# A change to a kernel

A Trainium2 kernel in raw Bass. Each change is traced through the code before it is run; then its result is given, and at the end why.

## The inputs

The reference program's inputs, by name, type and shape:

~~~text
x: float32 [3125, 256]
src: int32 [50000]
dst: int32 [50000]
edge_attr_16: float32 [50000, 16]
edge_type_3: int32 [50000]
node_type_6: int32 [3125]
L0_gnn_Wk: float32 [6, 256, 256]
L0_gnn_bk: float32 [6, 256]
L0_gnn_Wq: float32 [6, 256, 256]
L0_gnn_bq: float32 [6, 256]
L0_gnn_Wv: float32 [6, 256, 256]
L0_gnn_bv: float32 [6, 256]
L0_gnn_relation_pri: float32 [3, 8]
L0_gnn_Wa: float32 [3, 32, 32]
L0_gnn_Wm: float32 [3, 32, 32]
L0_gnn_ln_g: float32 [256]
L0_gnn_ln_b: float32 [256]
L0_mix_Wqkv: float32 [768, 256]
L0_mix_ln1_g: float32 [256]
L0_mix_ln1_b: float32 [256]
L0_mix_W1: float32 [256, 256]
L0_mix_b1: float32 [256]
L0_mix_W2: float32 [256, 256]
L0_mix_b2: float32 [256]
L0_mix_ln2_g: float32 [256]
L0_mix_ln2_b: float32 [256]
L0_ffn_attention_mask: float32 [8, 1, 1, 128]
L0_ffn_wr: float32 [256, 1]
L0_ffn_br: float32 [1]
L0_ffn_w1: float32 [256, 1024]
L0_ffn_b1: float32 [1024]
L0_ffn_w2: float32 [1024, 256]
L0_ffn_b2: float32 [256]
~~~

## The kernel

This version passes the check below. Parts that the changes do not touch are left out, as marked.

~~~python
from contextlib import ExitStack
import numpy as np
import concourse.bass as bass
import concourse.mybir as mybir
F32 = mybir.dt.float32
I32 = mybir.dt.int32
BF16 = mybir.dt.bfloat16
ALU = mybir.AluOpType
ACT = mybir.ActivationFunctionType
AX = mybir.AxisListType.X
RMAX = bass.bass_isa.ReduceOp.max
ds = bass.ds
P = 128
N, D = 3125, 256
C = D // P
H, DK = 8, 32
NTY, ETY = 6, 3
TH = ETY * H
NT = -(-N // P)
NP = NT * P
LAST = N - (NT - 1) * P
NS = (N + NTY * (P - 1)) // P
# ... lines 23 to 32 left out
KW = WN * ETY
# ... lines 34 to 51 left out
BITS, ROUNDS = 4, 8
# ... lines 53 to 55 left out
def build(nc, a, out):
    def scratch(name, shape, dt=F32):
        return nc.dram_tensor(name, shape, dt, kind="Internal").ap()
    kv_d = scratch("kv_scratch", (NP + NS * P, 2 * D))
    q_d = scratch("q_scratch", (NP + NS * P, ETY * D))
# ... lines 61 to 64 left out
    perm_d = scratch("perm_scratch", (NS * P, 1), I32)
    v_d = scratch("edge_v_scratch", (NB, P, BT * D))
    x_d = a["x"]
    q_rows = q_d.rearrange("n (t d) -> (n t) d", d=D)
    with ExitStack() as ctx:
# ... lines 70 to 88 left out
        ident = sb("ident", [P, P])
        identb = sb("identb", [P, P], BF16)
        ones = sb("ones", [P, P])
        wqT = sb("wqT", [P, C, D])
        w1T = sb("w1T", [P, C, D])
        w2T = sb("w2T", [P, C, D])
        vec_names = ["L0_gnn_ln_g", "L0_gnn_ln_b", "L0_mix_ln2_g", "L0_mix_ln2_b", "L0_mix_b2", "L0_ffn_b2"]
        vecs = {n: sb("v_" + n, [P, D]) for n in vec_names}
# ... lines 97 to 103 left out
        bd_m = sb("bd_m", [P, ETY, P])
        iota_n = sb("iota_n", [P, 1])
        nhalf = sb("nhalf", [P, NT])
        kvd = sb("kvd", [P, C, 132])
# ... lines 108 to 111 left out
        mask3 = sb("mask3", [P, ET, ETY], BF16)
# ... lines 113 to 128 left out
        bd_a = big.take(C, ETY, P)
# ... lines 130 to 145 left out
        slot_i = big.take(NS).bitcast(I32)
        slot_j = big.take(NS)
# ... lines 148 to 163 left out
        slot_ty = big.take(NS)
        slot_tyi = big.take(NS).bitcast(I32)
        from_i = big.take(NS).bitcast(I32)
        to_i = big.take(NS).bitcast(I32)
# ... lines 168 to 176 left out
        xgT = edge.take(2, D)
        wq = edge.take(2, C * D)
        qT = edge.take(2, C * P)
        mix_end = big.at
        big.reset(mix_at)
        qmin = big.take(2, D)
        qexp = big.take(2, D)
        qf = big.take(2, D)
        tx = big.take(2, D)
        xh = big.take(2, D)
        x1T = big.take(3, D)
        hT = big.take(2, D)
        assert big.at <= rel_end
        big.reset(xs_at)
        x2m = big.take(2, D)
# ... lines 192 to 196 left out
        tab_kv = edge.take(2, 2 * D)
        tab_q = edge.take(2, ETY * D)
# ... lines 199 to 235 left out
        selT = edge.take(C, ETY, P)
# ... lines 237 to 251 left out
        stg = [big.take(C, ETY, UN * RW) for _ in range(2)]
        keep = big.take(2, UN // CG, D)
        fsp = big.take(C, ETY, NG)
# ... lines 255 to 260 left out
        heads, tails, total = wqT, w1T, w2T
# ... lines 262 to 280 left out
        psum = ctx.enter_context(nc.psum_tensor("ps", [P, 8 * 512], F32))
        ps = [psum[:, i * 512:(i + 1) * 512] for i in range(8)]
# ... lines 283 to 298 left out
        class Tile:
            def __init__(self, i, k, n):
                self.i, self.k, self.n, self.t = i, k, n, 2 * i + k
            def at(self, d):
                j = self.k + d
                v = Tile(self.i + j // 2, j % 2, self.n)
                return None if isinstance(v.t, int) and not 0 <= v.t < self.n else v
        def over(eng, n, body, first=1, more=0, ahead=1):
            for t in range(2 * first):
                body(Tile(t // 2, t % 2, n))
            end = (n - ahead) // 2
            with eng.Fori(first, end) as i:
                body(Tile(i, 0, n))
                body(Tile(i, 1, n))
            for t in range(2 * end, n + more):
                body(Tile(t // 2, t % 2, n))
        def flat(n, body, more=0):
            for t in range(n + more):
                body(Tile(t // 2, t % 2, n))
        def seen(eng, event, tile, unit=1):
            if tile is not None:
                eng.wait_ge(event[tile.k], unit * (tile.i + 1))
        def seen_all(eng, event, n, unit=1):
            seen(eng, event, Tile((n - 1) // 2, (n - 1) % 2, n), unit)
            seen(eng, event, Tile((n - 2) // 2, (n - 2) % 2, n), unit)
# ... lines 324 to 343 left out
        def window_marks(c, dve, dist_t, in_t):
            c(dve.scalar_tensor_tensor(in_t, dist_t, 0.0, valid[:, :], ALU.is_ge, ALU.mult))
            c(dve.scalar_tensor_tensor(in_t, dist_t, float(WN), in_t, ALU.is_lt, ALU.mult))
            c(dve.scalar_tensor_tensor(dist_t, dist_t, float(ETY), typf[:, :], ALU.mult, ALU.add))
            c(dve.scalar_tensor_tensor(dist_t, dist_t, 1.0, in_t, ALU.add, ALU.mult))
            c(dve.tensor_scalar(keyb[:, :], dist_t, -1.0, None, ALU.add))
        def type_marks(c, dve, in_t, tmp):
            for t in range(ETY):
# ... lines 352 to 371 left out
        g_in, g_T, g_Tc, g_w, g_kv, g_kvc, g_q, g_qc, g_qp, g_qpc, g_kvout, g_qout = (
            pair(n) for n in ("g_rows", "g_T", "g_Tc", "g_weights", "g_kv", "g_kvc", "g_q", "g_qc", "g_qp", "g_qpc",
                              "g_kv_stored", "g_q_stored"))
        m_q, m_min, m_exp, m_kf, m_t, m_tx, m_r1, m_rs, m_xh, m_T, m_x1, m_h, m_g, m_y, m_c, m_r2, m_out, m_st = (
            pair(n) for n in ("mix_q", "mix_min", "mix_exp", "mix_kf", "mix_t", "mix_tx", "mix_rstd_1", "mix_shift", "mix_xh",
                              "mix_turned", "mix_x1", "mix_h", "mix_gelu", "mix_y", "mix_stats_2", "mix_rstd_2", "mix_out",
# ... lines 378 to 380 left out
        with nc.Block() as block:
            @block.sync
            def _(sp):
# ... lines 384 to 405 left out
                sp.dma_start(perm_d.rearrange("(j p) o -> j (p o)", p=P), perm_i[0:NS, :]).then_inc(s_pinit, 16)
                qkv = a["mix_WqkvT"].rearrange("(c p) o -> p c o", p=P)
                sp.dma_start(wkvT, qkv[:, :, D:3 * D]).then_inc(s_vec, 16)
                sp.dma_start(wqT[:, :, :], qkv[:, :, 0:D]).then_inc(s_vec, 16)
# ... lines 410 to 427 left out
                for n in vec_names:
                    spread(vecs[n][:, :], a[n].rearrange("(r d) -> r d", r=1), D)
# ... lines 430 to 435 left out
                sp.dma_start(w1T[:, :, :], a["mix_W1T"].rearrange("(c p) o -> p c o", p=P)).then_inc(s_vec, 16)
# ... lines 437 to 443 left out
                for t in range(ETY):
                    sp.dma_start(q_d[N:NP, t * D:(t + 1) * D], rows[LAST:P, NT - 1, :]).then_inc(s_xnst, 16)
# ... lines 446 to 452 left out
                sp.dma_start(perm_i[0:NS, :], perm_d.rearrange("(j p) o -> j (p o)", p=P)).then_inc(s_pback, 16)
# ... lines 454 to 457 left out
                flat(NT, keep_mix)
                seen_all(sp, m_st, NT, 16)
                sp.wait_ge(s_colst, 16 * 5)
                sp.wait_ge(s_xnst, 16 * (5 + ETY))
            @block.gpsimd
            def _(pool):
                c = Chain(pool, pc)
                pool.memset(raw[:, 0:2, ERAW - 1, :], 0)
                pool.memset(raw[:, 2, ERAW - 1, :], ETY)
# ... lines 467 to 470 left out
                c(pool.memset(ident[:, :], 0.0))
                c(pool.affine_select(out=ident[:, :], in_=ident[:, :], compare_op=ALU.not_equal, fill=1.0, base=0,
# ... lines 473 to 477 left out
                c(pool.iota(slot_i, pattern=[[1, NS]], base=0, channel_multiplier=0))
                c(pool.iota(node_i, pattern=[[P, NT]], base=0, channel_multiplier=1))
                pool.tensor_copy(slot_j, slot_i)
                pool.tensor_copy(identb[:, :], ident[:, :])
# ... lines 482 to 496 left out
                for t in range(NT):
                    n = P if t < NT - 1 else LAST
                    pool.indirect_dma_start(perm_d[:, :], bass.IndirectOffsetOnAxis(ap=pos_i[0:n, t:t + 1], axis=0),
# ... lines 500 to 506 left out
                pool.wait_ge(s_perm, 1)
                pool.wait_ge(s_xnst, 16 * (5 + ETY))
                def load(t):
                    if t is None:
                        return
                    seen(pool, g_T, t.at(-2))
# ... lines 513 to 534 stand in the diff
                        return
                    seen(pool, ready, t)
# ... lines 537 to 546 stand in the diff
                    if t is None:
                        return
                    seen(act, T_ps, t.at(-2))
                    seen(act, xn_done, t)
                    settle(act)
                    act.activation(xs[:, ds(t.k, 1), :], rows[:, ds(t.t, 1), :], ACT.Copy).then_inc(xs_done[t.k], 1)
                def front(t):
                    if t is None:
# ... lines 555 to 558 left out
                    act.activation(cols[:, :, ds(t.t * P, P)], chunks(ps[t.k][:, 0:D]), ACT.Copy).then_inc(cols_done[t.k], 1)
                def body(t):
                    front(t.at(1))
                    fixed(t.at(2))
                    seen(act, acc_done, t.at(-2))
                    seen(act, k_ps, t)
                    act.activation(vf[t.k][:, :, 0:P], chunks(ps[4 + t.k][:, 0:D]), ACT.Copy).then_inc(v_done[t.k], 1)
                    seen(act, kf_done, t.at(-2))
                    seen(act, min_done, t)
                    act.activation(kexp[:, t.k, :], kmin[:, t.k, :], ACT.Exp).then_inc(exp_done[t.k], 1)
                act.wait_ge(s_zero, 1)
                fixed(Tile(0, 0, NT))
                fixed(Tile(0, 1, NT))
                front(Tile(0, 0, NT))
                over(act, NT, body, ahead=2)
                def turn_in(t):
                    if t is None:
                        return
                    seen(act, g_q, t.at(-2))
                    seen(act, g_T, t)
                    act.activation(xgT[:, t.k, :], ps[0][:, 0:D], ACT.Copy).then_inc(g_Tc[t.k], 1)
                def weights(t):
                    if t is None:
                        return
                    ty = act.value_load(slot_tyi[0:1, t.t:t.t + 1], min_val=0, max_val=NTY - 1)
                    seen(act, g_q, t.at(-2))
                    settle(act)
                    act.activation(wq[:, t.k, :].rearrange("p (c o) -> p c o", c=C),
                                   wall[:, ds(ty, 1), :, 2 * D:3 * D].rearrange("p a c o -> p (a c) o"), ACT.Copy
                                   ).then_inc(g_w[t.k], 1)
                def q_out(t):
                    if t is None:
                        return
                    seen(act, g_qout, t.at(-2), 16)
# ... lines 593 to 612 stand in the diff
                    seen(act, m_rs, t)
                    seen(act, m_T, t.at(-2))
                    act.activation(xh[:, t.k, :], tx[:, t.k, :], ACT.Identity, bias=nmr[:, t.k:t.k + 1],
                                   scale=rss[:, t.k, 0:1]).then_inc(m_xh[t.k], 1)
                def elu(t):
                    if t is None:
# ... lines 619 to 625 stand in the diff
                def affine(t):
                    if t is None:
                        return
# ... lines 629 to 635 stand in the diff
                    if t is None:
                        return
# ... lines 638 to 652 stand in the diff
                pe.wait_ge(s_tyf, 1)
                pe.transpose(ps[7][:, 0:NT], typ_t[0:NT, :], ident[0:NT, 0:NT]).then_inc(s_tyT, 1)
                pe.wait_ge(s_isty, 1)
                marked = is_ty.rearrange("p y t -> p (y t)")
                pe.matmul(ps[7][:, 0:NTY * NT], tri, marked, start=True, stop=True)
                pe.matmul(ps[7][:, 256:256 + NTY * NT], ones[:, :], marked, start=True, stop=True).then_inc(s_tysum, 1)
                pe.wait_ge(s_rawf, 1)
                for j in range(3):
                    for b in range(ERAW):
                        r = min(P, ET - b * P)
                        ins = pe.transpose(ps[j][:, b * P:b * P + r], rawf[0:r, j, b * P:(b + 1) * P], ident[0:r, 0:r])
# ... lines 664 to 671 left out
                def front(t):
                    if t is None:
# ... lines 674 to 676 left out
                    for ch in range(C):
                        ins = pe.transpose(ps[t.k][:, ch * P:(ch + 1) * P], xs[:, t.k, ch * P:(ch + 1) * P], ident[:, :])
                    ins.then_inc(T_ps[t.k], 1)
                def back(t, n=P):
                    if t is None:
# ... lines 682 to 688 left out
                def body(t):
                    front(t.at(1))
                    back(t.at(-2))
                    seen(pe, xT_done, t)
                    seen(pe, kf_done, t.at(-2))
                    seen(pe, v_done, t.at(-2))
                    for j in range(2):
                        for ch in range(C):
                            ins = pe.matmul(ps[2 + 2 * j + t.k][:, 0:D], xT_s[:, t.k, ch * P:(ch + 1) * P],
                                            wkvT[:, ch, j * D:(1 + j) * D], start=(ch == 0), stop=(ch == C - 1))
                    ins.then_inc(k_ps[t.k], 1)
                front(Tile(0, 0, NT))
                over(pe, NT, body)
                back(Tile((NT - 2) // 2, 1, NT))
                back(Tile((NT - 1) // 2, 0, NT), LAST)
                pe.matmul(ps[6][:, 0:2 * 129], zero[:, 0:P], zero[:, 0:2 * 129], start=False, stop=True).then_inc(s_closed, 1)
                pe.wait_ge(s_permf, 1)
                pe.transpose(ps[7][:, 0:NS], perm_f[0:NS, :], ident[0:NS, 0:NS]).then_inc(s_permT, 1)
                pe.wait_ge(s_perm, 1)
                pe.wait_ge(s_kvd, 1)
                pe.wait_ge(s_w, 48)
                pe.wait_ge(s_pri, 1)
# ... lines 711 to 717 stand in the diff
                    ins.then_inc(g_T[t.k], 1)
# ... lines 719 to 771 stand in the diff
                    if t is None:
                        return
                    seen(pe, m_x1, t)
# ... lines 775 to 781 stand in the diff
                    if t is None:
# ... lines 783 to 811 stand in the diff
                dve.memset(bd_a, 0.0)
                dve.memset(bd_m[:, :, :], 0.0).then_inc(s_bdz, 1)
                dve.wait_ge(s_types, 32)
                dve.wait_ge(s_const, 1)
                dve.tensor_copy(typ_t[0:NT, :], typ_i[0:NT, :]).then_inc(s_tyf, 1)
# ... lines 817 to 871 left out
                dve.tensor_scalar(base_q[:, :], base0, float(ETY), None, ALU.mult)
# ... lines 873 to 890 left out
                def front(t):
                    if t is None:
                        return
                    row = rows[:, ds(t.t, 1), :]
                    dve.tensor_scalar(row, row, mv_all[:, ds(t.t, 1), 0:1].rearrange("p a b -> p (a b)"),
                                      rstd_all[:, ds(t.t, 1)], ALU.subtract, ALU.mult).then_inc(xn_done[t.k], 1)
                def back(t):
                    if t is None:
# ... lines 899 to 903 left out
                def body(t):
                    front(t.at(2))
                    back(t.at(-1))
                    seen(dve, k_ps, t)
                    seen(dve, exp_done, t.at(-2))
                    dve.tensor_scalar(kmin[:, t.k, :], ps[2 + t.k][:, 0:D], 0.0, None, ALU.min).then_inc(min_done[t.k], 1)
                front(Tile(0, 0, NT))
                front(Tile(0, 1, NT))
                over(dve, NT, body, ahead=2)
                back(Tile((NT - 1) // 2, 0, NT))
# ... lines 914 to 916 left out
                dve.tensor_copy(perm_f[0:NS, :], perm_i[0:NS, :]).then_inc(s_permf, 1)
                dve.wait_ge(s_closed, 1)
                for ch in range(C):
                    c(dve.tensor_tensor(kvd[:, ch, 0:P], ps[6][:, ch * 129:ch * 129 + P], hmask[:, 0:P], ALU.mult))
                    c(dve.tensor_copy(zero[:, ch:ch + 1], ps[6][:, ch * 129 + P:ch * 129 + P + 1]))
                    c(dve.tensor_scalar(kvd[:, ch, P:P + 4], hmask[:, P:P + 4], zero[:, ch:ch + 1], None, ALU.mult))
                dve.wait_ge(s_permT, 1)
                c(dve.tensor_copy(to_i, ps[7][:, 0:NS]))
                c(dve.tensor_scalar(from_i, ps[7][:, 0:NS], float(N - 1), None, ALU.min))
                dve.wait_ge(s_vec, 16 * N_VEC)
                dve.wait_ge(s_bd, 16 * (P // DK) * (C + 1))
                c(dve.tensor_tensor(vecs["L0_mix_ln2_b"][:, :], vecs["L0_mix_ln2_b"][:, :], vecs["L0_gnn_ln_b"][:, :], ALU.add))
                c(dve.tensor_scalar(pri[:, :], pri[:, :], float(1.0 / np.sqrt(DK).astype(np.float32)), None, ALU.mult))
                for ch in range(C):
                    m = bd_a[:, ch, :, :].rearrange("p t (h d) -> p t h d", d=DK)
                    ins = dve.tensor_tensor(m, m, pri[:, :].rearrange("p (t h d) -> p t h d", t=ETY, d=1)
                                            [:, :, 4 * ch:4 * ch + 4, :].to_broadcast([P, ETY, 4, DK]), ALU.mult)
                ins.then_inc(s_pri, 1)
                seen_all(dve, xT_done, NT)
# ... lines 936 to 956 stand in the diff
                        return
                    seen(dve, m_r1, t)
                    seen(dve, m_xh, t.at(-2))
# ... lines 960 to 973 stand in the diff
                                         ALU.add))
                    cm(dve.reciprocal(den[:, t.k, :], den[:, t.k, :]))
                    cm(dve.tensor_tensor(tx[:, t.k, :].rearrange("p (c h d) -> p c h d", c=C, d=DK),
                                         t3d[:, :, 0:P].rearrange("p c (h d) -> p c h d", d=DK),
                                         den[:, t.k, :].rearrange("p (c h d) -> p c h d", c=C, d=1).to_broadcast([P, C, 4, DK]),
                                         ALU.mult))
                    cm(dve.tensor_tensor(tx[:, t.k, :], tx[:, t.k, :], rows[:, t.t, :], ALU.add))
                    cm(dve.bn_stats(sts[:, t.k, :], tx[:, t.k, :]))
                    dve.bn_aggr(mvs[:, t.k, :], sts[:, t.k, :]).then_inc(m_tx[t.k], 1)
                def residual(t):
                    if t is None:
# ... lines 985 to 991 stand in the diff
                    if t is None:
                        return
                    seen(dve, m_c, t)
                    cm(dve.scalar_tensor_tensor(x2m[:, t.k, :], x2m[:, t.k, :], mvs[:, 2 + t.k, 0:1], vecs["L0_mix_ln2_g"][:, :],
                                                ALU.subtract, ALU.mult))
                    seen(dve, m_r2, t)
# ... lines 998 to 1011 stand in the diff
        bc, ab, oh, oT, oc, qd, pr, sc, ms, yd, ye, ud, ue = (sem(n) for n in (
            "keys_spread", "distances", "onehotT", "onehot_ps", "onehot", "q_rows", "products", "scores", "messages",
            "rows_summed", "rows_kept", "sums_ps", "sums_kept"))
        mk, mxd, mT, mr, mB, sbt, exd, zz, ws = (sem(n) for n in (
            "marked", "maxima", "maxima_turned", "maxima_known", "maxima_spread", "subtracted", "exponentials",
            "totals", "weights"))
# ... lines 1018 to 1035 left out
        with nc.Block() as block:
            @block.sync
            def _(sp):
                def q_window(g):
                    s, u = g % QRING, g // QRING
                    at_least(sp, qd, g - QRING + 1)
                    for hg in range(2):
                        at = sp.value_load(base_q[0:1, 2 * g + hg:2 * g + hg + 1], min_val=0, max_val=ETY * (NP - KW // ETY - 1))
                        sp.dma_start(qwin[64 * hg:64 * hg + 64, s, :], q_rows[ds(at, 64), :]).then_inc(qin[s], 16)
# ... lines 1045 to 1049 left out
                with sp.If(n > 1):
                    sp.wait_ge(fb_d, 16 * (NB + 1))
                    sp.wait_ge(fb_p, 1)
                    with sp.Fori(0, NPASS) as r:
                        for hg in range(2):
                            with sp.Fori(0, NB) as b:
                                sp.wait_ge(fb_k, (2 * r + hg) * NB + b + 1)
                                settle(sp)
                                sp.dma_start(fb_v.rearrange("p k d -> p (k d)"),
                                             v_d[ds(b, 1), :, :].rearrange("b p d -> p (b d)")).then_inc(fb_h, 16)
            @block.gpsimd
            def _(pool):
                def rows_of(g):
                    s = g % RING
                    at_least(pool, yd, g - RING + 1)
                    for k in range(EG):
                        e = EG * g + k
                        pool.indirect_dma_start(kv[:, s, k, :], None, kv_d[0:N, :],
                                                bass.IndirectOffsetOnAxis(ap=src_i[:, e:e + 1], axis=0)).then_inc(got[s], 16)
# ... lines 1069 to 1072 left out
                for ch in range(C):
                    v = selT[:, ch, :, :].rearrange("p t (g d) -> p t g d", d=DK)
                    c(pool.affine_select(out=v, in_=v, compare_op=ALU.not_equal, fill=1.0, base=-4 * ch,
                                         pattern=[[-H, ETY], [-1, 4], [0, DK]], channel_multiplier=1))
# ... lines 1077 to 1081 left out
                with pool.If(n > 1):
# ... lines 1083 to 1086 left out
                    with pool.Fori(0, NB) as b:
# ... lines 1088 to 1090 left out
                        pool.tensor_copy(fb_idx, src_i[:, ds(b * BT, BT)]).then_inc(fb_l, 1)
                        pool.tensor_copy(fb_idq, fb_qi[:, ds(b * BT, BT)]).then_inc(fb_l, 1)
                        pool.wait_ge(fb_l, 2 * b + 2)
                        settle(pool)
                        for k in range(BT):
                            pool.indirect_dma_start(kv[:, k // EG, k % EG, :], None, kv_d[0:N, :],
                                                    bass.IndirectOffsetOnAxis(ap=fb_idx[:, k:k + 1], axis=0)
                                                    ).then_inc(fb_b, 16)
                            pool.indirect_dma_start(fb_q[:, k, :], None, q_rows[0:N * ETY, :],
                                                    bass.IndirectOffsetOnAxis(ap=fb_idq[:, k:k + 1], axis=0)
                                                    ).then_inc(fb_b, 16)
            @block.scalar
            def _(act):
                def distances(g):
# ... lines 1105 to 1110 left out
                    act.activation(ohT[:, g % 2, :], dist, ACT.Relu, bias=ones[:, 0:1], scale=-1.0).then_inc(oh, 1)
# ... lines 1112 to 1152 left out
                with act.If(n > 1):
                    act.wait_ge(s_zk, 1)
                    act.sem_inc(fb_d, 16)
                    with act.Fori(0, NB) as b:
                        act.wait_ge(fb_b, 16 * 2 * BT * (b + 1))
                        settle(act)
                        act.dma_start(v_d[ds(b, 1), :, :].rearrange("b p (k d) -> p (b k) d", d=D),
# ... lines 1160 to 1163 left out
            def _(pe):
# ... lines 1165 to 1174 left out
                def turn_onehot(g):
# ... lines 1176 to 1178 left out
                    for k in range(2):
                        ins = pe.transpose(oh_ps[:, k * P:(k + 1) * P], ohT[:, g % 2, k * P:(k + 1) * P], ident[:, :])
# ... lines 1181 to 1205 left out
                def turn_sums(g):
# ... lines 1207 to 1209 left out
                    for ch in range(C):
                        ins = pe.transpose(sum_ps[:, ch * P:(ch + 1) * P], ysum[:, ch * P:(ch + 1) * P], ident[:, :])
# ... lines 1212 to 1220 left out
                def turn_maxima(b):
# ... lines 1222 to 1225 left out
                    pe.transpose(ps[1][:, 0:P], mx[:, b % 2, :], ident[:, :]).then_inc(mT, 1)
                def spread_maxima(b):
# ... lines 1228 to 1231 left out
                    pe.matmul(mB_ps, mall[0:TH, b:b + 1].to_broadcast([TH, P]), ident[0:TH, 0:TH],
# ... lines 1233 to 1251 left out
                with pe.If(n > 1):
                    pe.wait_ge(fb_e, 1)
                    pe.transpose(ps[1][:, 0:P], mx[:, 0, :], ident[:, :]).then_inc(fb_e, 1)
                    pe.wait_ge(fb_e, 3)
                    pe.matmul(mB_ps, fb_mT[0:TH, :].to_broadcast([TH, P]), ident[0:TH, 0:TH],
# ... lines 1257 to 1270 left out
            def _(dve):
# ... lines 1272 to 1290 left out
                def mark(b):
# ... lines 1292 to 1295 left out
                    dve.tensor_tensor(s3[:, b % 2, 0:BT * TH].rearrange("p (k t h) -> p k t h", t=ETY, h=H),
                                      scr[:, b % 2, :].rearrange("p (k t h) -> p k t h", t=1, h=H).to_broadcast([P, BT, ETY, H]),
                                      mask3[:, BT * b:BT * (b + 1), :].rearrange("p k (t h) -> p k t h", h=1)
                                      .to_broadcast([P, BT, ETY, H]), ALU.add).then_inc(mk, 1)
# ... lines 1300 to 1318 left out
                def weights(b):
                    if not in_range(2 * b):
                        return
                    dve.wait_ge(exd, b + 1)
                    dve.tensor_reduce(wgt[:, b % 2, :].rearrange("p (k h) -> p k h", h=H),
                                      ex[:, b % 2, :].rearrange("p (k t h) -> p k h t", t=ETY, h=H), AX, ALU.add
                                      ).then_inc(ws, 1)
# ... lines 1326 to 1338 left out
                for b in range(NB + 2):
# ... lines 1340 to 1346 left out
                    weights(b - 1)
# ... lines 1348 to 1353 left out
                with dve.If(n > 1):
                    c1, c2, cw = Chain(dve, fb_v1), Chain(dve, fb_v2), Chain(dve, fb_f2)
                    dve.sem_inc(fb_c, 1)
                    c1(dve.tensor_scalar(fb_in, typf[:, :], float(ETY - 1), None, ALU.min))
                    c1(dve.scalar_tensor_tensor(fb_f, dstf[:, :], float(ETY), fb_in, ALU.mult, ALU.add))
                    dve.tensor_copy(fb_qi, fb_f).then_inc(fb_a, 1)
                    c2.start = 0
                    with dve.Fori(0, NB) as b:
# ... lines 1362 to 1366 left out
                        dve.tensor_reduce(fb_s[:, ds(b * BT, BT), :], k_rows.rearrange("p k (h d) -> p k h d", d=DK), AX,
# ... lines 1368 to 1370 left out
                    c1(dve.tensor_tensor(fb_s3.rearrange("p e (t h) -> p e t h", h=H),
                                         fb_s.rearrange("p e (t h) -> p e t h", t=1).to_broadcast([P, ET, ETY, H]),
                                         mask3[:, :, :].rearrange("p e (t h) -> p e t h", h=1).to_broadcast([P, ET, ETY, H]),
# ... lines 1374 to 1383 left out
                    dve.tensor_reduce(fb_w, fb_s3.rearrange("p e (t h) -> p e h t", t=ETY), AX, ALU.add)
# ... lines 1385 to 1396 left out
                    with dve.Fori(0, NPASS) as r:
                        for hg in range(2):
# ... lines 1399 to 1404 left out
                            with dve.Fori(0, NB) as b:
# ... lines 1406 to 1408 left out
                                dve.tensor_tensor(fb_oh, fb_iota.rearrange("p (k m) -> p k m", k=1).to_broadcast([P, BT, KW + 1]),
                                                  keyb[:, ds(b * BT, BT)].rearrange("p (k m) -> p k m", m=1)
                                                  .to_broadcast([P, BT, KW + 1]), ALU.is_equal)
                                v = fb_v.rearrange("p k (h d) -> p k h d", d=DK)
                                dve.tensor_tensor(v, v, fb_w[:, ds(b * BT, BT), :].rearrange("p k (h d) -> p k h d", d=1)
# ... lines 1414 to 1421 left out
                            cw(dve.tensor_copy(
                                ustore[:, ds(r, 1), :, hg * KW:(hg + 1) * KW].rearrange("p a c k -> p (a c) k"),
# ... lines 1424 to 1441 left out
        x3_T, x3_Tc, h_ps, hd, y_in, y_ok, out_ok, out_st = (sem(n) for n in (
            "xf_turned", "xf_copied", "h_ps", "h", "y_ps", "y", "out", "out_stored"))
# ... lines 1444 to 1452 left out
        def scale(eng, k, ch):
            n, g0 = unit_groups(k), k * UN
            return eng.tensor_tensor(stg[k % 2][:, ch, :, 0:n * RW].rearrange("p t (g m) -> p t g m", g=n),
                                     ustore[:, g0:g0 + n, ch, :].rearrange("p g (m t) -> p t g m", t=ETY),
                                     fsp[:, ch, :, g0:g0 + n].rearrange("p t (g m) -> p t g m", m=1)
                                     .to_broadcast([P, ETY, n, RW]), ALU.mult)
# ... lines 1459 to 1471 left out
        with nc.Block() as block:
# ... lines 1473 to 1529 left out
            def _(pool):
# ... lines 1531 to 1536 left out
                for k in range(NU):
                    at_least(pool, ck_ps, chunks_through(k - 2) if k > 1 else 0)
                    scale(pool, k, 1).then_inc(sc_second, 1)
# ... lines 1540 to 1543 left out
                def load_tails(part):
                    pool.indirect_dma_start(tails[0:HW, part, :], None, agg_d[0:1 + (T_AT - 1 if part else (HALF_AT + 1) * UN * RW), :],
                                            bass.IndirectOffsetOnAxis(ap=tail_i[0:HW, part:part + 1], axis=0)
# ... lines 1547 to 1561 left out
                def gather(t):
# ... lines 1563 to 1565 left out
                    pool.indirect_dma_start(ga[:, t % GR, :], None, agg_d[0:AR, :],
                                            bass.IndirectOffsetOnAxis(ap=node_i3[:, t:t + 1], axis=0)
# ... lines 1568 to 1584 left out
            def _(act):
# ... lines 1586 to 1588 left out
                for ch in range(C):
                    ins = act.activation(fsp[:, ch, :, :].rearrange("p t g -> p (t g)"), ps[1 + ch][:, 0:ETY * NG], ACT.Copy)
# ... lines 1591 to 1605 left out
                def gelu(p, q):
                    w = len(period(p)) * P
                    at_least(act, y_in, min(NT, GT * (p - 1)))
                    act.wait_ge(h_ps, p * NQ + q + 1)
                    for j in range(FS):
                        f = q * FS + j
                        ins = act.activation(fh[:, p % 2, f, 0:w], hslot[q % 2][:, j * GT * P:j * GT * P + w],
                                             ACT.Gelu_apprx_tanh, bias=fb1[:, f:f + 1])
                    ins.then_inc(hd, 1)
                n = puts(0, GT)
                for p in range(NPER + 1):
                    if p < NPER:
                        for q in range(NQ):
                            gelu(p, q)
# ... lines 1620 to 1624 left out
            def _(pe):
# ... lines 1626 to 1633 left out
                for ch in range(C):
                    for t in range(ETY):
# ... lines 1636 to 1638 left out
                for ck in range(NCK):
                    k, n, at = ck // (UN // CG), chunk_groups(ck) * RW, ck % (UN // CG) * CR
                    at_least(pe, ck_kept, ck - 3)
                    for ch, scaled in enumerate((sc_first, sc_second)):
                        pe.wait_ge(scaled, k + 1)
                        for t in range(ETY):
                            ins = pe.matmul(ps[4 + ck % 4][0:n, ch * P:(ch + 1) * P], stg[k % 2][:, ch, t, at:at + n],
                                            bd_m[:, t, :], start=(t == 0), stop=(t == ETY - 1))
# ... lines 1647 to 1658 left out
                def turn(t):
                    pe.wait_ge(x3d, t + 1)
                    at_least(pe, x3_Tc, t - 1)
                    for ch in range(C):
                        ins = pe.transpose(ps[6 + t % 2][:, ch * P:(ch + 1) * P], x3[:, t % XR, ch * P:(ch + 1) * P], ident[:, :])
# ... lines 1664 to 1710 left out
            def _(dve):
# ... lines 1712 to 1773 left out
                for k in range(NU):
                    at_least(dve, ck_ps, chunks_through(k - 2) if k > 1 else 0)
                    scale(dve, k, 0).then_inc(sc_first, 1)
# ... lines 1777 to 1788 left out
                def keep_y(t):
                    dve.wait_ge(y_in, t + 1)
                    dve.tensor_tensor(cols[:, :, t * P:(t + 1) * P], chunks(ps[4 + t % 2][:, 0:D]),
                                      chunks(vecs["L0_ffn_b2"][:, :]), ALU.add).then_inc(y_ok, 1)
                def layer_norms(i):
# ... lines 1794 to 1800 left out
                    if mid:
                        dve.wait_ge(r3, 2 * m + 2)
                        at_least(dve, rwd, m - 2)
                        dve.scalar_tensor_tensor(gb[:, m % 3, :], ga[:, m % GR, :], mv3[:, m % 3, 0:1], vecs["L0_gnn_ln_g"][:, :],
# ... lines 1805 to 1849 left out
                def digit(r):
                    shift = 32 - BITS * (r + 1)
# ... lines 1852 to 1941 left out
~~~

## The check

Each version is built for the chip and then run in the instruction-level simulator with its race detector on. The run must end, and the outputs must be finite and agree with the reference within bounds. A version can fail by a data race, a semaphore race, a deadlock, NaN or inf, wrong values, a read of memory that it has not written, or a refusal by the build. The simulator fills memory that was never written with NaN and refuses most reads of bytes that still belong to an earlier tile.

## Change 1, to the kernel above

~~~diff
--- before.py
+++ after.py
@@ -513,22 +513,18 @@
                     pool.indirect_dma_start(xg[:, t.k, :], None, xn_d[:, :],
                                             bass.IndirectOffsetOnAxis(ap=from_i[:, t.t:t.t + 1], axis=0)
                                             ).then_inc(g_in[t.k], 16)
-                def store(t):
-                    if t is None:
-                        return
-                    where = bass.IndirectOffsetOnAxis(ap=to_i[:, t.t:t.t + 1], axis=0)
+                def where(t):
+                    return bass.IndirectOffsetOnAxis(ap=to_i[:, t.t:t.t + 1], axis=0)
+                def store_kv(t):
+                    if t is None:
+                        return
                     seen(pool, g_kvc, t)
-                    pool.indirect_dma_start(kv_d[:, :], where, tab_kv[:, t.k, :], None).then_inc(g_kvout[t.k], 16)
+                    pool.indirect_dma_start(kv_d[:, :], where(t), tab_kv[:, t.k, :], None).then_inc(g_kvout[t.k], 16)
+                def store_q(t):
+                    if t is None:
+                        return
                     seen(pool, g_qpc, t)
-                    pool.indirect_dma_start(q_d[:, :], where, tab_q[:, t.k, :], None).then_inc(g_qout[t.k], 16)
-                def body(t):
-                    load(t.at(2))
-                    store(t.at(-1))
-                load(Tile(0, 0, NS))
-                load(Tile(0, 1, NS))
-                flat(NS, body, more=1)
-                seen_all(pool, g_kvout, NS, 16)
-                seen_all(pool, g_qout, NS, 16)
+                    pool.indirect_dma_start(q_d[:, :], where(t), tab_q[:, t.k, :], None).then_inc(g_qout[t.k], 16)
                 cm = Chain(pool, pmx)
                 def roots(t, ready, done, n):
                     if t is None:
@@ -537,10 +533,17 @@
                     j = 2 * n + t.k
                     cm(pool.tensor_scalar(rss[:, j, 1:2], mvs[:, j, 1:2], EPS_LN, None, ALU.add))
                     pool.tensor_tensor(rss[:, j, 0:1], rss[:, j, 1:2], nhalf[:, 0:1], ALU.pow).then_inc(done[t.k], 1)
-                def mix(t):
-                    roots(t.at(-5), m_c, m_r2, 1)
-                    roots(t.at(-1), m_tx, m_r1, 0)
-                flat(NT, mix, more=5)
+                load(Tile(0, 0, NS))
+                load(Tile(0, 1, NS))
+                for s in range(NS + 1):
+                    t, m = Tile(s // 2, s % 2, NS), Tile(s // 2, s % 2, NT)
+                    load(t.at(2))
+                    store_kv(t.at(0))
+                    roots(m.at(-1), m_tx, m_r1, 0)
+                    roots(m.at(-4), m_c, m_r2, 1)
+                    store_q(t.at(-1))
+                seen_all(pool, g_kvout, NS, 16)
+                seen_all(pool, g_qout, NS, 16)
             @block.scalar
             def _(act):
                 def fixed(t):
@@ -593,20 +596,15 @@
                     seen(act, g_qp, t)
                     for ch in range(C):
                         ins = act.activation(tab_q[:, t.k, :].rearrange("p (t c n) -> p t c n", c=C, n=P)[:, :, ch, :],
-                                             ps[4 + 2 * t.k + ch][:, 0:ETY * P].rearrange("p (t n) -> p t n", t=ETY),
+                                             ps[3 + ch][:, 0:ETY * P].rearrange("p (t n) -> p t n", t=ETY),
                                              ACT.Copy)
                     ins.then_inc(g_qpc[t.k], 1)
-                def tables(t):
-                    weights(t.at(1))
-                    turn_in(t.at(1))
-                    q_out(t.at(-1))
                 seen_all(act, acc_done, NT)
                 act.wait_ge(s_kvd, 1)
                 act.wait_ge(s_w, 48)
                 act.wait_ge(s_perm, 1)
                 weights(Tile(0, 0, NS))
                 turn_in(Tile(0, 0, NS))
-                flat(NS, tables, more=1)
                 def centre(t):
                     if t is None:
                         return
@@ -619,7 +617,7 @@
                         return
                     seen(act, m_q, t)
                     seen(act, m_exp, t.at(-2))
-                    act.activation(qmin[:, t.k, :], ps[t.k][:, 0:D], ACT.Relu, scale=-1.0).then_inc(m_min[t.k], 1)
+                    act.activation(qmin[:, t.k, :], ps[2][:, 0:D], ACT.Relu, scale=-1.0).then_inc(m_min[t.k], 1)
                     seen(act, m_kf, t.at(-2))
                     seen(act, m_min, t)
                     act.activation(qexp[:, t.k, :], qmin[:, t.k, :], ACT.Exp, scale=-1.0).then_inc(m_exp[t.k], 1)
@@ -629,7 +627,7 @@
                     seen(act, m_T, t)
                     seen(act, m_y, t.at(-3))
                     for ch in range(C):
-                        ins = act.activation(x1T[:, t.t % 3, ch * P:(ch + 1) * P], ps[4][:, ch * P:(ch + 1) * P], ACT.Identity,
+                        ins = act.activation(x1T[:, t.t % 3, ch * P:(ch + 1) * P], ps[6][:, ch * P:(ch + 1) * P], ACT.Identity,
                                              bias=ln1b[:, ch:ch + 1], scale=ln1g[:, ch:ch + 1])
                     ins.then_inc(m_x1[t.k], 1)
                 def gelu(t):
@@ -638,15 +636,18 @@
                     seen(act, m_h, t)
                     seen(act, m_y, t.at(-2))
                     for j in range(C):
-                        ins = act.activation(hT[:, t.k, j * P:(j + 1) * P], ps[5][:, j * P:(j + 1) * P], ACT.Gelu,
+                        ins = act.activation(hT[:, t.k, j * P:(j + 1) * P], ps[7][:, j * P:(j + 1) * P], ACT.Gelu,
                                              bias=b1c[:, j:j + 1])
                     ins.then_inc(m_g[t.k], 1)
-                def mix(t):
-                    centre(t.at(-2))
-                    elu(t if t.t < NT else None)
-                    gelu(t.at(-3))
-                    affine(t.at(-2))
-                flat(NT, mix, more=3)
+                for s in range(NS + 1):
+                    t, m = Tile(s // 2, s % 2, NS), Tile(s // 2, s % 2, NT)
+                    elu(m.at(0))
+                    weights(t.at(1))
+                    gelu(m.at(-3))
+                    centre(m.at(-1))
+                    q_out(t.at(-1))
+                    turn_in(t.at(1))
+                    affine(m.at(-2))
             @block.tensor
             def _(pe):
                 pe.wait_ge(s_const, 1)
@@ -711,7 +712,7 @@
                 def turn_in(t):
                     if t is None:
                         return
-                    seen(pe, g_Tc, t.at(-1))
+                    seen(pe, g_qc, t.at(-1))
                     seen(pe, g_in, t, 16)
                     for ch in range(C):
                         ins = pe.transpose(ps[0][:, ch * P:(ch + 1) * P], xg[:, t.k, ch * P:(ch + 1) * P], ident[:, :])
@@ -719,53 +720,50 @@
                 def by_type(t):
                     if t is None:
                         return
-                    seen(pe, g_qpc, t.at(-2))
+                    seen(pe, g_qpc, t.at(-1))
                     seen(pe, g_qc, t)
                     for ch in range(C):
-                        ins = pe.matmul(ps[4 + 2 * t.k + ch][:, 0:ETY * P], qT[:, t.k, ch * P:(ch + 1) * P],
+                        ins = pe.matmul(ps[3 + ch][:, 0:ETY * P], qT[:, t.k, ch * P:(ch + 1) * P],
                                         bd_a[:, ch, :, :].rearrange("p t m -> p (t m)"), start=True, stop=True)
                     ins.then_inc(g_qp[t.k], 1)
-                def tables(t):
-                    if t.t == NS:
-                        by_type(t.at(-1))
+                def keys_values(t):
+                    if t is None:
                         return
                     ty = pe.value_load(slot_tyi[0:1, t.t:t.t + 1], min_val=0, max_val=NTY - 1)
                     seen(pe, g_Tc, t)
-                    seen(pe, g_kvc, t.at(-2))
+                    seen(pe, g_kvc, t.at(-1))
                     settle(pe)
                     for ch in range(C):
-                        ins = pe.matmul(ps[1 + t.k][:, :], xgT[:, t.k, ch * P:(ch + 1) * P],
+                        ins = pe.matmul(ps[1][:, :], xgT[:, t.k, ch * P:(ch + 1) * P],
                                         wall[:, ds(ty, 1), ch, 0:2 * D].rearrange("p a o -> p (a o)"),
                                         start=(ch == 0), stop=(ch == C - 1))
                     ins.then_inc(g_kv[t.k], 1)
+                def queries(t):
+                    if t is None:
+                        return
                     seen(pe, g_w, t)
-                    seen(pe, g_qc, t.at(-1))
                     for o in range(C):
                         for ch in range(C):
-                            ins = pe.matmul(ps[3][:, o * P:(o + 1) * P], wq[:, t.k, ch * D + o * P:ch * D + (o + 1) * P],
+                            ins = pe.matmul(ps[0][:, o * P:(o + 1) * P], wq[:, t.k, ch * D + o * P:ch * D + (o + 1) * P],
                                             xgT[:, t.k, ch * P:(ch + 1) * P], start=(ch == 0), stop=(ch == C - 1))
                     ins.then_inc(g_q[t.k], 1)
-                    by_type(t.at(-1))
-                    turn_in(t.at(1))
                 turn_in(Tile(0, 0, NS))
-                flat(NS, tables, more=1)
-                seen_all(pe, g_kvc, NS)
-                seen_all(pe, g_qc, NS)
-                seen_all(pe, g_qpc, NS)
                 def mix_q(t):
-                    seen(pe, m_kf, t.at(-2))
+                    if t is None:
+                        return
+                    seen(pe, m_kf, t.at(-1))
                     for o in range(C):
                         for ch in range(C):
-                            ins = pe.matmul(ps[t.k][:, o * P:(o + 1) * P], wqT[:, ch, o * P:(o + 1) * P],
+                            ins = pe.matmul(ps[2][:, o * P:(o + 1) * P], wqT[:, ch, o * P:(o + 1) * P],
                                             cols[:, ch, t.t * P:(t.t + 1) * P], start=(ch == 0), stop=(ch == C - 1))
                     ins.then_inc(m_q[t.k], 1)
                 def mix_t(t):
                     if t is None:
                         return
                     seen(pe, m_kf, t)
-                    seen(pe, m_tx, t.at(-2))
+                    seen(pe, m_tx, t.at(-1))
                     for ch in range(C):
-                        ins = pe.matmul(ps[2 + t.k][:, ch * 132:(ch + 1) * 132], qf[:, t.k, ch * P:(ch + 1) * P], kvd[:, ch, :],
+                        ins = pe.matmul(ps[5][:, ch * 132:(ch + 1) * 132], qf[:, t.k, ch * P:(ch + 1) * P], kvd[:, ch, :],
                                         start=True, stop=True)
                     ins.then_inc(m_t[t.k], 1)
                 def mix_h(t):
@@ -775,7 +773,7 @@
                     seen(pe, m_g, t.at(-1))
                     for o in range(C):
                         for ch in range(C):
-                            ins = pe.matmul(ps[5][:, o * P:(o + 1) * P], w1T[:, ch, o * P:(o + 1) * P],
+                            ins = pe.matmul(ps[7][:, o * P:(o + 1) * P], w1T[:, ch, o * P:(o + 1) * P],
                                             x1T[:, t.t % 3, ch * P:(ch + 1) * P], start=(ch == 0), stop=(ch == C - 1))
                     ins.then_inc(m_h[t.k], 1)
                 def mix_turn(t):
@@ -783,29 +781,34 @@
                         return
                     seen(pe, m_xh, t)
                     seen(pe, m_x1, t.at(-1))
+                    seen(pe, m_c, t.at(-2))
                     for ch in range(C):
-                        ins = pe.transpose(ps[4][:, ch * P:(ch + 1) * P], xh[:, t.k, ch * P:(ch + 1) * P], ident[:, :])
+                        ins = pe.transpose(ps[6][:, ch * P:(ch + 1) * P], xh[:, t.k, ch * P:(ch + 1) * P], ident[:, :])
                     ins.then_inc(m_T[t.k], 1)
                 def mix_y(t):
                     if t is None:
                         return
                     seen(pe, m_g, t)
-                    seen(pe, m_c, t.at(-2))
-                    y_ps = ps[6 + t.k][:, 0:D]
+                    seen(pe, m_x1, t.at(1))
+                    seen(pe, m_c, t.at(-1))
+                    y_ps = ps[6][:, 0:D]
                     pe.matmul(y_ps, hT[:, t.k, 0:P], w2T[:, 0, :], start=True, stop=False)
                     for ch in range(C):
                         pe.matmul(y_ps[:, ch * P:(ch + 1) * P], x1T[:, t.t % 3, ch * P:(ch + 1) * P], ident[:, :],
                                   start=False, stop=False, skip_group_check=True)
                     ins = pe.matmul(y_ps, hT[:, t.k, P:2 * P], w2T[:, 1, :], start=False, stop=True)
                     ins.then_inc(m_y[t.k], 1)
-                def mix(t):
-                    if t.t < NT:
-                        mix_q(t)
-                    mix_t(t.at(-1))
-                    mix_h(t.at(-3))
-                    mix_turn(t.at(-2))
-                    mix_y(t.at(-4))
-                flat(NT, mix, more=4)
+                for s in range(NS + 1):
+                    t, m = Tile(s // 2, s % 2, NS), Tile(s // 2, s % 2, NT)
+                    mix_q(m.at(0))
+                    keys_values(t.at(0))
+                    mix_t(m.at(-1))
+                    mix_h(m.at(-3))
+                    queries(t.at(0))
+                    mix_y(m.at(-4))
+                    by_type(t.at(-1))
+                    turn_in(t.at(1))
+                    mix_turn(m.at(-2))
             @block.vector
             def _(dve):
                 c = Chain(dve, vc)
@@ -936,21 +939,26 @@
                 dve.sem_inc(s_perm, 1)
                 dve.sem_inc(s_kvd, 1)
                 def kv_out(t):
+                    if t is None:
+                        return
                     ty = dve.value_load(slot_tyi[0:1, t.t:t.t + 1], min_val=0, max_val=NTY - 1)
                     seen(dve, g_kvout, t.at(-2), 16)
                     seen(dve, g_kv, t)
                     settle(dve)
-                    dve.tensor_tensor(tab_kv[:, ds(t.k, 1), :], ps[1 + t.k][:, :].rearrange("p (a o) -> p a o", a=1),
+                    dve.tensor_tensor(tab_kv[:, ds(t.k, 1), :], ps[1][:, :].rearrange("p (a o) -> p a o", a=1),
                                       kv_bias[:, ds(ty, 1), :], ALU.add).then_inc(g_kvc[t.k], 1)
+                    return ty
+                def q_bias_in(t, ty):
+                    if t is None:
+                        return
                     seen(dve, g_qp, t.at(-2))
                     seen(dve, g_q, t)
                     settle(dve)
                     dve.tensor_tensor(qT[:, t.k, :].rearrange("p (o n) -> p o n", n=P),
-                                      ps[3][:, 0:C * P].rearrange("p (o n) -> p o n", n=P),
+                                      ps[0][:, 0:C * P].rearrange("p (o n) -> p o n", n=P),
                                       q_bias[:, ds(ty, 1), :].rearrange("p a (o n) -> p (a o) n", n=1)
                                       .to_broadcast([P, C, P]), ALU.add).then_inc(g_qc[t.k], 1)
                 dve.wait_ge(s_bias, 16 * (2 * NTY + 1))
-                flat(NS, kv_out)
                 cm = Chain(dve, vmx)
                 def shift(t):
                     if t is None:
@@ -960,14 +968,16 @@
                     dve.scalar_tensor_tensor(nmr[:, t.k:t.k + 1], mvs[:, t.k, 0:1], -1.0, rss[:, t.k, 0:1], ALU.mult, ALU.mult
                                              ).then_inc(m_rs[t.k], 1)
                 def elu(t):
+                    if t is None:
+                        return
                     seen(dve, m_t, t.at(-2))
                     seen(dve, m_exp, t)
-                    dve.scalar_tensor_tensor(qf[:, t.k, :], ps[t.k][:, 0:D], 0.0, qexp[:, t.k, :], ALU.max, ALU.add
+                    dve.scalar_tensor_tensor(qf[:, t.k, :], ps[2][:, 0:D], 0.0, qexp[:, t.k, :], ALU.max, ALU.add
                                              ).then_inc(m_kf[t.k], 1)
                 def attend(t):
                     if t is None:
                         return
-                    t3d = ps[2 + t.k][:, 0:C * 132].rearrange("p (c m) -> p c m", c=C)
+                    t3d = ps[5][:, 0:C * 132].rearrange("p (c m) -> p c m", c=C)
                     seen(dve, m_t, t)
                     seen(dve, m_xh, t.at(-2))
                     cm(dve.tensor_scalar(den[:, t.k, :].rearrange("p (c h) -> p c h", c=C), t3d[:, :, P:P + 4], EPS_ATTN, None,
@@ -985,7 +995,7 @@
                         return
                     seen(dve, m_y, t)
                     seen(dve, m_out, t.at(-2))
-                    cm(dve.tensor_tensor(x2m[:, t.k, :], ps[6 + t.k][:, 0:D], vecs["L0_mix_b2"][:, :], ALU.add))
+                    cm(dve.tensor_tensor(x2m[:, t.k, :], ps[6][:, 0:D], vecs["L0_mix_b2"][:, :], ALU.add))
                     cm(dve.bn_stats(sts[:, 2 + t.k, :], x2m[:, t.k, :]))
                     dve.bn_aggr(mvs[:, 2 + t.k, :], sts[:, 2 + t.k, :]).then_inc(m_c[t.k], 1)
                 def finish(t):
@@ -998,14 +1008,15 @@
                     seen(dve, m_st, t.at(-2), 16)
                     dve.scalar_tensor_tensor(mo[:, t.k, :], x2m[:, t.k, :], rss[:, 2 + t.k, 0:1], vecs["L0_mix_ln2_b"][:, :],
                                              ALU.mult, ALU.add).then_inc(m_out[t.k], 1)
-                def mix(t):
-                    shift(t.at(-2))
-                    if t.t < NT:
-                        elu(t)
-                    residual(t.at(-5))
-                    attend(t.at(-1))
-                    finish(t.at(-6))
-                flat(NT, mix, more=6)
+                for s in range(NS + 1):
+                    t, m = Tile(s // 2, s % 2, NS), Tile(s // 2, s % 2, NT)
+                    finish(m.at(-5))
+                    ty = kv_out(t.at(0))
+                    elu(m.at(0))
+                    attend(m.at(-1))
+                    q_bias_in(t.at(0), ty)
+                    residual(m.at(-4))
+                    shift(m.at(-1))
         new_stage()
         got = [sem(f"rows_in{k}") for k in range(RING)]
         qin = [sem(f"q_window_in{k}") for k in range(QRING)]
~~~

### Trace

1. The diff in order.
   - Pool: `store` splits into `store_kv` and `store_q`. One loop of NS+1 trips replaces two, holding loads, stores and `roots`.
   - ACT: `q_out` reads `ps[3 + ch]`, `elu` reads ps[2], `affine` ps[6], `gelu` ps[7]. One merged loop.
   - PE: `turn_in` waits `g_qc` at -1, and `by_type` uses banks 3 and 4. `keys_values` uses bank 1 and `queries` bank 0. `mix_q` uses bank 2, `mix_t` 5, `mix_h` 7, `mix_turn` and `mix_y` 6. Three `seen_all` go.
   - DVE: `kv_out` returns `ty`, and `q_bias_in` reads ps[0]. `elu`, `attend` and `residual` follow the new banks. One merged loop.
   - No allocation line changes.

2. Trip counts. NT = 25, and NS = (3125 + 762) // 128 = 30, so s runs 0..30. `at` gives None outside 0..n-1 and all helpers return on None. The last table tile is 29: `by_type`, `q_out` and `store_q` reach it at s=30. The last mix tile is 24: `finish(m.at(-5))` reaches it at s=29, `mix_y` and `residual` at s=28. `m.at(0)` is None from s=25. Every tile is handled once.

3. Bank 0. Does `queries(s)` overwrite the transposed rows before ACT has them? `keys_values(s)` waits `g_Tc(s)` first on the same PE queue. `turn_in(s+1)` writes bank 0 only after `seen(pe, g_qc, t.at(-1))`, which is `g_qc(s)`, incremented by the DVE read of ps[0]. Closed.

4. Banks 1, 3 and 4. `keys_values(s)` waits `g_kvc(s-1)`, the DVE read. `by_type(s-1)` waits `g_qpc(s-2)`, the ACT read of both banks. ETY*P = 384 floats is 1536 bytes, inside 2 KiB. The `ps[1]` output is exactly 512 floats.

5. Banks 2, 5 and 7. `mix_q(s)` waits `m_kf(s-1)`; DVE `elu` waits `m_exp`, which follows ACT's read of ps[2], so both readers are done and do not read together. `mix_t(s-1)` waits `m_tx(s-2)`, the end of `attend`. Bank 7 waits `m_g(t-1)`.

6. Bank 6 holds two products. At s=4 PE issues `mix_y(0)`, then `mix_turn(2)`. `mix_y(0)` waits `m_x1(1)`, so ACT has read `mix_turn(1)` from s=3, and `m_c(-1)` is skipped. `mix_turn(2)` waits `m_c(0)`, so DVE has read ps[6]. At s=5 `mix_y(1)` waits `m_x1(2)` and `m_c(0)`, and `mix_turn(3)` waits `m_c(1)`. At s=28 `mix_y(24)` has `t.at(1)` None, but its own `m_x1(24)` is implied by `m_h(24)` and `m_g(24)`, which it waits for. The accumulation starts with `start=True`; the Trainium skill's PSUM page says this clears the bank's written bits, and no other group is open there. Closed.

7. First writes after the previous stage. Bank 2 was read by DVE as `kmin`, and PE has waited `s_kvd`, raised on the DVE queue behind DVE's own waits on its later `c(...)` steps. Bank 6 was read into `kvd` and bank 7 into `to_i`, both before the same signals. Bank 1 follows `g_Tc(0)`, after ACT's earlier copies. `wqT` is covered by `dve.wait_ge(s_vec, 16 * N_VEC)` ahead of `s_pri`, which PE waits. For `cols` tile 0, the exact PE wait stands in left-out lines.

8. Can the merged orders deadlock? Middle trip s=10.
   - PE: `mix_q(10)` needs `m_kf(9)`; `keys_values(10)` needs ACT `turn_in(10)` of trip 9; `mix_h(7)` needs `affine(7)` of trip 9; `queries(10)` needs `weights(10)` of trip 9; `mix_y(6)` needs `gelu(6)` and `affine(7)` of trip 9. `turn_in(11)` needs DVE `q_bias_in(10)`, and `mix_turn(8)` needs `residual(6)`.
   - DVE: `kv_out(10)` and `attend(9)` follow PE items already issued. `elu(10)` needs ACT `elu(10)`, first in ACT's trip. `q_bias_in(10)` needs `queries(10)`, and `residual(6)` needs `mix_y(6)`, which PE issues before it blocks on `m_c(6)`. `shift(9)` needs Pool `roots(9)`.
   - Pool: `store_kv(10)` follows `kv_out(10)`, `roots(9)` follows `attend(9)`, `roots(6)` follows `residual(6)`, and `store_q(9)` follows ACT `q_out(9)`.
   - ACT: `gelu(7)` needs `mix_h(7)`. `centre(9)` waits `shift(9)`; the latter's chain needs PE up to `mix_y(6)` and no later ACT item of trip 10. `q_out(9)` needs `by_type(9)`, `turn_in(11)` needs PE `turn_in(11)`, and `affine(8)` needs `mix_turn(8)`.
   
   No edge returns. At s=0, `load(0)` and `load(1)` precede the Pool loop and the prologue supplies `g_w(0)` and `g_Tc(0)`. Pool `load(s+2)` waits `g_T(s)`, issued in trip s-1.

9. Ring buffers. `x1T` has three slots: `affine(8)` writes slot 2 after `m_y(5)`. `wq` and `xgT` for tile s+1 wait `g_q(s-1)`. `qT` waits `g_qp(t-2)`. `tab_kv` and `tab_q` wait the 16-unit store counts. `rss` is rewritten by Pool for tile t after `m_tx(t)`, and `attend` had waited `m_xh(t-2)`, the last ACT reader. `mvs[2 + t.k]` is overwritten by `residual` only after `m_out(t-2)`.

10. Semaphores. Each event pair keeps one producing engine and rises one tile at a time per parity, so no wait has a second source. `ty` survives between `kv_out` and `q_bias_in` with no other `value_load` on DVE; trip 30 passes None to both.

11. Storage. Formerly `mix_q(0)` came after `seen_all(pe, g_kvc, NS)` and its fellows; now `qmin` is written by ACT at s=0 while `bd_a`, `kv_bias` and `wall` are live. Do the mix buffers share their bytes? `big.reset(mix_at)` starts qmin, qexp, qf, tx, xh, x1T and hT: 5*512 + 768 + 512 = 3840 floats up to `rel_end`. The lines setting `mix_at`, `rel_end` and `xs_at` are left out. `xgT`, `wq`, `qT`, `tab_kv` and `tab_q` come from `edge`, so they do not collide with those. Whether `bd_a` or `kv_bias` lies in that span cannot be read from the printed lines. An overlap would make an ACT write race with a PE or DVE read.

12. Weighing. No printed line yields a fault: banks are disjoint or guarded, and the order has no cycle. The riskiest access in print is the shared bank 6, closed by `seen(pe, m_c, t.at(-2))` and `seen(pe, m_x1, t.at(1))`. The open risk is the overlay in step 11, which would show as a data race. The forecast is a pass with that reservation.

Verdict before the run: it passes the check (chance of passing: 62 in 100).

### Result

The version passed the check. It also gave the right result on a Trainium2 chip.

## Why change 1 passed

A near version failed with a data race:

~~~text
PsumBankConflict: PSUM bank conflict (core 0): PE WRITE(ps) and the earlier DVE READ(ps) both use PSUM bank 6, partitions 0-31, and nothing orders them: the earlier instruction is DVE instruction #587 and engine PE is only synchronized with DVE instructions through #586.
Prior Instruction I-6260 : DVE TensorTensor wait:S[s1_mix_out1]>=11 out=[dt.float32@big_set+33836:[[36984, 128], [1, 256]]] in=[dt.float32@ps_set+3072:[[4096, 128], [1, 256]], dt.float32@v_L0_mix_b2_set:[[256, 128], [1, 256]]] op=AluOpType.add  update:S[s1_mix_step]++1
[cut]
~~~

From that version to this one:

~~~diff
--- before.py
+++ after.py
@@ -791,4 +791,5 @@
                     seen(pe, m_g, t)
                     seen(pe, m_x1, t.at(1))
+                    seen(pe, m_c, t.at(-1))
                     y_ps = ps[6][:, 0:D]
                     pe.matmul(y_ps, hT[:, t.k, 0:P], w2T[:, 0, :], start=True, stop=False)
~~~

The place that could most easily break is PSUM bank 6, which now holds both `mix_turn`'s transposes and `mix_y`'s sums. `residual(t-1)` reads the bank on DVE, and `mix_y(t)` then overwrites it from PE.

For tiles 1 to 23 another line already orders the pair; tile 0 has no earlier `residual`. `mix_turn(t+1)` is issued one trip before `mix_y(t)`, and its `seen(pe, m_c, t.at(-2))` waits for `m_c(t-1)`. At tile 24 there is no `mix_turn(25)`, so `mix_y(24)` has only its own waits. `seen(pe, m_x1, t.at(1))` does nothing there because `t.at(1)` is None. The added `seen(pe, m_c, t.at(-1))` waits for `m_c(23)`, raised after the read.

The near version lacked that line. Its message shows a DVE add from `ps_set+3072` (bank 6, 6*512) waiting `s1_mix_out1` >= 11. In `residual` this is `seen(dve, m_out, t.at(-2))` for tile 21, so the reader is `residual(23)`. The PE writer is not named; from the code it is likely `mix_y(24)`.

The deciding rule comes from the message: nothing ordered the two accesses. The Trainium skill's PSUM page adds that hardware does not arbitrate a TensorE write against a VectorE read in one bank and quadrant. The near version on the chip: not run.

The trace in hindsight. The forecast was right. Step 6 decided it: it listed the `m_c(t-1)` wait for tile 1 but, at `mix_y(24)`, checked only `m_x1` and left out `m_c(23)`, the one wait there that covers the read by `residual(23)`.

Step 12 is false: bank 6 "closed by `seen(pe, m_c, t.at(-2))` and `seen(pe, m_x1, t.at(1))`". The near version had both lines and failed; tile 24 needs `seen(pe, m_c, t.at(-1))`.

Step 7 on `cols` and step 11 on `mix_at`, `rel_end` and `xs_at` rested on left-out lines, and step 11 took `edge` as apart from `big` without its definition. The simulator's pass reports no race from these overlays; the chip's right result is separate evidence.

To carry over. When a merged pipeline puts two products in one PSUM bank, check the last tile by hand: a wait carried by the other product's next issue is gone once that issue no longer exists.
